# A change to a kernel

A Trainium2 kernel in raw Bass. Each change is traced through the code before it is run; then its result is given, and at the end why.

## The inputs

From the reference program:

~~~python
kernel_name = 'mk_audio_tower_d1_tok_audfeat1024_r4_a0508b'
~~~

The reference program's inputs, by name, type and shape:

~~~text
x: float32 [64, 125, 256]
L0_tok_Wd: float32 [512, 512]
L0_tok_bd: float32 [512]
L0_tok_Wp: float32 [256, 512]
L0_tok_bp: float32 [256]
L0_tok_gamma: float32 [256]
L0_tok_beta: float32 [256]
L0_attn_Wq: float32 [256, 256]
L0_attn_Wk: float32 [256, 256]
L0_attn_Wv: float32 [256, 256]
L0_attn_Wo: float32 [256, 256]
L0_attn_W_down_kv: float32 [256, 64]
L0_attn_W_up_k: float32 [64, 256]
L0_attn_W_up_v: float32 [64, 256]
L0_ffn_W1: float32 [4, 256, 1024]
L0_ffn_b1: float32 [4, 1024]
L0_ffn_W2: float32 [4, 1024, 256]
L0_ffn_b2: float32 [4, 256]
L0_ffn_Wu: float32 [256, 1]
L0_ffn_bu: float32 [1]
~~~

## The kernel

This version passes the check below. Parts that the changes do not touch are left out, as marked.

~~~python
from contextlib import ExitStack
import concourse.bass as bass
from concourse import mybir
F32 = mybir.dt.float32
F32R = mybir.dt.float32r
ALU = mybir.AluOpType
ACT = mybir.ActivationFunctionType
AX = mybir.AxisListType
P = 128
CLIPS, FRAMES, D = 64, 125, 256
S = FRAMES // 2
HALF = 64
TILES = CLIPS // 2
ROWS = 2 * S
PAIRS = TILES // 2
PC = 2 * ROWS
F2D = 2 * D
HEADS, DH, LAT = 16, 16, 64
HPQ = 4
FF, EXPERTS = 1024, 4
KD, KF, KT = D // P, F2D // P, FF // P
CHUNKS, TPC = 8, TILES // 8
# ... lines 23 to 29 left out
SLOTS = 3
FAST = 7
# ... lines 32 to 58 left out
def turned_groups(s):
    if s < FAST:
        return [KF * s + i for i in range(4)]
    g = KF * FAST + 2 * (s - FAST)
    return [g, None, None, g + 1] if g < GROUPS else [None] * 4
def y_tiles(s):
    if 1 <= s <= FAST:
        return 2 * s - 2, 2 * s - 1, None
    t = s + FAST - 2
    return None, None, t if 2 * FAST <= t < TILES else None
def y_before(s):
    return 0 if s < 1 else min(2 * (s - 1), 2 * FAST) if s <= FAST + 1 else max(2 * FAST, min(TILES, s + FAST - 2))
def unit_slots(s):
    if s < DENSE:
        a, d = 2 * (s - 8) + 1, 2 * (s - 7)
        return a if a > 0 else None, None, None, d if d >= 0 else None
# ... lines 75 to 81 stand in the diff
    if i < DENSE_UNIT:
        return 0
    return (0, 5)[i % 2] if i <= LINEAR else (0, 5, 6)[(i - LINEAR) % 3]
def f_before(i):
    return max((j for j in range(max(0, i - 3), i) if f_bank(j) == f_bank(i)), default=-1)
def build(nc, xT, wdT, bdT, wpT, bp, gamma, beta, wq_in, wkT, wvT, wo_in, wdown_in, wupk_in, wupv_in,
          w12, b1T_in, b2, wu, bu, c_ident, c_decay, c_headmask, c_gate, out):
    ctx = ExitStack()
    with ctx:
        def sem(name):
            return ctx.enter_context(nc.semaphore(name))
        def sb(name, shape, dt=F32, stack=None):
            return (stack or ctx).enter_context(nc.sbuf_tensor(name, shape, dt))
        x2_hi = [sb(f"x2_hi{i}", [P, KD, CW], F32R) for i in range(2)]
        x2_lo = [sb(f"x2_lo{i}", [P, KD, CW], F32R) for i in range(2)]
        resid = sb("resid", [P, TILES, D])
        we_hi = [sb("we_hi0", [P, 2 * WCOLS], F32R)]
        we_lo = [sb("we_lo0", [P, 2 * WCOLS], F32R)]
        fh_hi = sb("fh_hi", [P, SLOTS, 2 * TPC, HALF], F32R)
        fh_lo = sb("fh_lo", [P, SLOTS, 2 * TPC, HALF], F32R)
        ident = sb("ident_sb", [P, P])
# ... lines 103 to 113 left out
        psum = ctx.enter_context(nc.psum_tensor("psum", [P, 8, 512], F32))
# ... lines 115 to 131 left out
        pa = ExitStack()
# ... lines 133 to 142 left out
        wq_hi = sb("wq_hi", [P, KD, D], F32R, pa)
        wq_lo = sb("wq_lo", [P, KD, D], F32R, pa)
# ... lines 145 to 148 left out
        wupk2 = sb("wupk2", [P, D], F32R, pa)
# ... lines 150 to 156 left out
        decay = sb("decay", [P, S], stack=pa)
        headmask = sb("headmask", [P, HPQ], stack=pa)
        y_stats = sb("y_stats", [P, 6], stack=pa)
        y_mv = sb("y_mv", [P, 2], stack=pa)
        y_ve = sb("y_ve", [P, 1], stack=pa)
        y_rstd = sb("y_rstd", [P, 1], stack=pa)
        h0_stats = sb("h0_stats", [P, 2, 6], stack=pa)
        h0_mv = sb("h0_mv", [P, 2, 2], stack=pa)
        h0_ve = sb("h0_ve", [P, 2], stack=pa)
        h0_rstd = sb("h0_rstd", [P, 2], stack=pa)
        h1_stats = sb("h1_stats", [P, 6], stack=pa)
        h1_mv = sb("h1_mv", [P, 2], stack=pa)
        h1_ve = sb("h1_ve", [P, 1], stack=pa)
        h1_rstd = sb("h1_rstd", [P, 1], stack=pa)
        xn = sb("xn", [P, 2, D], stack=pa)
        xn2 = sb("xn2", [P, D], stack=pa)
        xnT_hi = sb("xnT_hi", [P, KD, PC], F32R, pa)
        xnT_lo = sb("xnT_lo", [P, KD, PC], F32R, pa)
# ... lines 175 to 188 stand in the diff
        pT_flat = pT[:, :, :].rearrange("p h q -> p (h q)")
        wq_raw, wo_raw = pT_flat[:, 0:KD * D], pT_flat[:, KD * D:2 * KD * D]
        pb = ExitStack()
        we_raw = sb("we_raw", [P, 2 * WCOLS], stack=pb)
        we_hi.append(sb("we_hi1", [P, 2 * WCOLS], F32R, pb))
        we_lo.append(sb("we_lo1", [P, 2 * WCOLS], F32R, pb))
        b2_b = sb("b2_b", [P, EXPERTS, D], stack=pb)
        pb.close()
        front_cols = 2 * KF * F2D + 3 * KF * PC + 4 * KF * 4 * HALF + 2 * KF * D + 2 * PC
        assert 3 * 2 * WCOLS + EXPERTS * D <= front_cols
        ps_xnT = psum[:, 2, :].rearrange("p (k j c) -> p k j c", k=KD, j=2)
        ps_lat = psum[:, 2, 0:PC]
        ps_qk = psum[:, 2, 0:KD * PC].rearrange("p (m c) -> p m c", m=KD)
        ps_sc = psum[:, 3:5, 0:2 * HPQ * S].rearrange("p b (m h k) -> p b m h k", m=KD, k=S)
        ps_sc_h = psum[:, 3:5, 0:2 * HPQ * S].rearrange("p b (h k) -> p b h k", k=S)
        ps_pT = psum[:, 3:5, :]
        ps_xT = psum[:, 6, 0:KD * P]
# ... lines 206 to 211 stand in the diff
        ld_first, ld_norm, ld_ident, ld_small, ld_we0, ld_b2 = (sem(s) for s in ("ld_first", "ld_norm", "ld_ident", "ld_small", "ld_we0", "ld_b2"))
        ld_we = [sem("ld_w1"), sem("ld_w2")]
        zeroed = sem("zeroed")
        wd_hi_ok, wd_lo_ok, wp_hi_ok, wp_lo_ok = (sem(s) for s in ("wd_hi_ok", "wd_lo_ok", "wp_hi_ok", "wp_lo_ok"))
        bias_hi_ok, bias_ok, wkv_ok, wkvd_sum, wkvd_hi_ok, wkvd_lo_ok = (sem(s) for s in ("bias_hi_ok", "bias_ok", "wkv_ok", "wkvd_sum", "wkvd_hi_ok", "wkvd_lo_ok"))
        wq_hi_ok, wq_lo_ok, wo_hi_ok, wo_lo_ok, wup_hi_ok, wup_lo_ok = (sem(s) for s in ("wq_hi_ok", "wq_lo_ok", "wo_hi_ok", "wo_lo_ok", "wup_hi_ok", "wup_lo_ok"))
        we0_hi_ok, we0_lo_ok, we_hi_ok, we_lo_ok = (sem(s) for s in ("we0_hi_ok", "we0_lo_ok", "we_hi_ok", "we_lo_ok"))
        x_in, x_hi_ok, x_lo_ok = sem("x_in"), sem("x_hi_ok"), sem("x_lo_ok")
        h_sum, h_ok, hT_hi_ok, hT_lo_ok = sem("h_sum"), sem("h_ok"), sem("hT_hi_ok"), sem("hT_lo_ok")
        y_sum, y_st_ok, y_mv_ok, y_ve_ok, y_rstd_ok = (sem(s) for s in ("y_sum", "y_st_ok", "y_mv_ok", "y_ve_ok", "y_rstd_ok"))
        y_cent, h0_ok = sem("y_cent"), sem("h0_ok")
# ... lines 223 to 233 stand in the diff
        x2_pair_back = [sem("x2_pair_back0"), sem("x2_pair_back1")]
        x2_back = [sem("x2_back0"), sem("x2_back1")]
        g_exp, g_step, w_ok = sem("g_exp"), sem("g_step"), sem("w_ok")
        f1_sum, f_ok, f_hi_ok, f_lo_ok, f2_sum = (sem(s) for s in ("f1_sum", "f_ok", "f_hi_ok", "f_lo_ok", "f2_sum"))
        y_added, b2_added, stored = sem("y_added"), sem("b2_added"), sem("stored")
        def after(eng, s, count):
            if count > 0:
                eng.wait_ge(s, count)
        def tile_in(n):
            return 0 <= n < TILES
        def tile_rows(t):
            return resid[:, t, :]
        def part(n):
            return slice(n * PW, (n + 1) * PW)
        def x_pair(s):
            if s < FAST:
# ... lines 250 to 252 left out
        def lat_pair(s):
            return (s - 3) // 2 if s % 2 and 0 <= (s - 3) // 2 < PAIRS else None
# ... lines 255 to 280 left out
        def _(sp):
# ... lines 282 to 295 left out
            sp.dma_start(ident[:, :], c_ident).then_inc(ld_ident, 16)
# ... lines 297 to 301 left out
            for half in range(2):
                sp.dma_start(wupk_raw[HALF * half:HALF * (half + 1), :], wupk_in).then_inc(ld_up, 16)
                sp.dma_start(wupv_raw[HALF * half:HALF * (half + 1), :], wupv_in).then_inc(ld_up, 16)
            load_x(2)
            sp.dma_start(wu_b[:, :], wu.partition_broadcast(P)).then_inc(ld_small, 16)
            sp.dma_start(neg_bu[:, :], bu.partition_broadcast(P)).then_inc(ld_small, 16)
            sp.dma_start(decay[:, :], c_decay).then_inc(ld_small, 16)
            sp.dma_start(headmask[:, :], c_headmask).then_inc(ld_small, 16)
            sp.dma_start(gate[:, :], c_gate).then_inc(ld_small, 16)
            sp.dma_start(b1T[:, :], b1T_in).then_inc(ld_small, 16)
# ... lines 312 to 322 left out
            def step(s):
# ... lines 324 to 330 left out
                if s % 2 and 0 <= p < PAIRS:
                    sp.wait_ge(x2_lo_ok, 2 * (p + 1))
                    cols = slice(PC * (p % 2), PC * (p % 2 + 1))
                    for i, t in enumerate((x2_hi[0], x2_lo[0])):
                        sp.dma_start(x2_dram[p // 2, i, :, :, cols], t[:, :, cols].bitcast(F32)).then_inc(x2_stored[p % 2], 16)
                if s == Y_END:
                    sp.wait_ge(y_sum, TILES)
# ... lines 338 to 347 left out
            def store(n):
# ... lines 349 to 352 left out
                for half in range(2):
                    for a, b in ((0, 48), (48, S)):
                        sp.dma_start(o[half, a:b], r[HALF * half + a:HALF * half + b, :, :]).then_inc(stored, 16)
# ... lines 356 to 377 left out
        def _(pool):
            nc.gpsimd.memset(hT_hi[:, :, :, :, S:].bitcast(F32), 0.0).then_inc(zeroed, 1)
            nc.gpsimd.memset(hT_lo[:, :, :, :, S:].bitcast(F32), 0.0).then_inc(zeroed, 1)
            nc.gpsimd.memset(bias2[:, :].bitcast(F32), 0.0).then_inc(zeroed, 1)
            nc.gpsimd.memset(ones[:, :].bitcast(F32), 1.0).then_inc(zeroed, 1)
            nc.gpsimd.memset(neg_half[:, :], -0.5).then_inc(zeroed, 1)
            nc.gpsimd.memset(eps[:, :], LN_EPS).then_inc(zeroed, 1)
            pool.wait_ge(zeroed, 6)
            def split_x(p):
                pool.wait_ge(x_hi_ok, p + 1)
                nc.gpsimd.tensor_tensor(x_lo[:, :, :].rearrange("p k c -> p (k c)"), x_raw[:, :, :].rearrange("p k c -> p (k c)"),
                                        x_hi[:, :, :].rearrange("p k c -> p (k c)").bitcast(F32), ALU.subtract).then_inc(x_lo_ok, 1)
# ... lines 390 to 392 left out
                pool.wait_ge(y_ve_ok, t + 1)
                nc.gpsimd.tensor_tensor(y_rstd[:, :], y_ve[:, :], neg_half[:, 0:1], ALU.pow).then_inc(y_rstd_ok, 1)
            def hidden_lo(gi):
                if gi is None:
                    return
                p, g = divmod(gi, KF)
# ... lines 399 to 411 stand in the diff
                                        ALU.subtract).then_inc(we0_lo_ok, 1)
            def split_we(e, i):
                pool.wait_ge(we_hi_ok, PARTS * (e - 1) + i + 1)
# ... lines 415 to 421 stand in the diff
                if s == 0:
                    split_x(0)
                    hidden_lo(turned[0])
                    nc.gpsimd.memset(lat_hi[:, :, S:].bitcast(F32), 0.0).then_inc(zeroed, 1)
                    nc.gpsimd.memset(lat_lo[:, :, S:].bitcast(F32), 0.0).then_inc(zeroed, 1)
# ... lines 427 to 434 stand in the diff
                    pool.wait_ge(clip_ok, n4 + 1)
                    nc.gpsimd.tensor_tensor(probs[:, n4 % 2, :, 0:S], probs[:, n4 % 2, :, 0:S],
                                            decay[:, :].unsqueeze(1).broadcast_to([P, HEADS, S]), ALU.mult).then_inc(decay_ok, 1)
# ... lines 438 to 449 stand in the diff
                if tile_in(n5):
                    pool.wait_ge(h1_mv_ok, n5 + 1)
                    nc.gpsimd.tensor_tensor(h1_ve[:, :], h1_mv[:, 1:2], eps[:, 0:1], ALU.add).then_inc(h1_ve_ok, 1)
                    pool.wait_ge(h1_ve_ok, n5 + 1)
                    nc.gpsimd.tensor_tensor(h1_rstd[:, :], h1_ve[:, :], neg_half[:, 0:1], ALU.pow).then_inc(h1_rstd_ok, 1)
                hidden_lo(turned[2])
                p = norm_pair(s)
                if p is not None:
# ... lines 458 to 477 left out
        def _(act):
            def split_wd(g):
                act.wait_ge(ld_wd[g], 16)
                nc.scalar.activation(wdT_hi[:, g, :, :].rearrange("p k c -> p (k c)"), wd_raw[:, g, :], ACT.Copy).then_inc(wd_hi_ok, 1)
            def split_x(p):
                act.wait_ge(x_in, 16 * (p + 1))
                after(act, h_sum, KF * p)
                nc.scalar.activation(x_hi[:, :, :].rearrange("p k c -> p (k c)"), x_raw[:, :, :].rearrange("p k c -> p (k c)"),
                                     ACT.Copy).then_inc(x_hi_ok, 1)
            def split_wp():
                act.wait_ge(ld_wp, 16)
                for i in range(2):
                    nc.scalar.activation(wpT_hi[:, 2 * i:2 * i + 2, :].rearrange("p a d -> p (a d)"),
                                         wp_raw[:, 2 * i * D:(2 * i + 2) * D], ACT.Copy).then_inc(wp_hi_ok, 1)
                act.wait_ge(zeroed, 6)
                act.wait_ge(ld_bias, 32)
                for row in (0, 32):
                    nc.scalar.activation(bias2[row:row + 1, :], bp_raw[row:row + 1, :], ACT.Copy).then_inc(bias_hi_ok, 1)
            def split_att():
                act.wait_ge(wkvd_sum, 1)
                for d in range(2):
                    nc.scalar.activation(wkvd_hi[:, :, d, :], ps_wkvd, ACT.Copy).then_inc(wkvd_hi_ok, 1)
                act.wait_ge(ld_att, 32)
                nc.scalar.activation(wq_hi[:, :, :].rearrange("p a b -> p (a b)"), wq_raw, ACT.Copy).then_inc(wq_hi_ok, 1)
                nc.scalar.activation(wo_hi[:, :, :].rearrange("p a b -> p (a b)"), wo_raw, ACT.Copy).then_inc(wo_hi_ok, 1)
                act.wait_ge(ld_up, 64)
                nc.scalar.activation(wupk2[:, :], wupk_raw, ACT.Copy).then_inc(wup_hi_ok, 1)
                nc.scalar.activation(wupv2[:, :], wupv_raw, ACT.Copy).then_inc(wup_hi_ok, 1)
            def hidden(gi):
# ... lines 507 to 511 left out
                nc.scalar.activation(hT[:, gi % 2, :], psum[:, h_bank(gi), 0:PC], ACT.Tanh, bias=bd_sb[:, g:g + 1]).then_inc(h_ok, 1)
                act.wait_ge(h_ok, gi + 1)
                after(act, y_sum, 2 * p - 2)
                nc.scalar.activation(hT_hi[:, p % 2, g, :, 0:S], hT[:, gi % 2, :].rearrange("p (b t) -> p b t", t=S),
                                     ACT.Copy).then_inc(hT_hi_ok, 1)
            def ffn_hidden(i):
# ... lines 518 to 531 left out
                nc.scalar.activation(fh_hi[:, i % SLOTS, :, 0:S], ps_f_clips(i), ACT.Copy).then_inc(f_hi_ok, 1)
            def split_we0(i):
                act.wait_ge(ld_we0, 16 if i < PARTS // 2 else 32)
                nc.scalar.activation(we_hi[0][:, part(i)], we_raw0[:, part(i % (PARTS // 2))], ACT.Copy).then_inc(we0_hi_ok, 1)
            def split_we(e, i):
                act.wait_ge(ld_we[2 * i // PARTS], 16 * e)
                nc.scalar.activation(we_hi[e % 2][:, part(i)], we_raw[:, part(i)], ACT.Copy).then_inc(we_hi_ok, 1)
            def step(s):
                n3, n4, n5, n6 = s - 3, s - 4, s - 5, s - 6
# ... lines 541 to 544 left out
                if tile_in(n6):
                    act.wait_ge(xn2_turned, n6 + 1)
# ... lines 547 to 550 left out
                    nc.scalar.activation(
                        x2_hi[0][:, :, x2_half(n6)].rearrange("p k (b t) -> p k b t", b=2),
                        ps_xT.rearrange("p (k b t) -> p k b t", k=KD, b=2)[:, :, :, 0:S], ACT.Copy).then_inc(x2_hi_ok, 1)
# ... lines 554 to 556 left out
                if p is not None:
                    act.wait_ge(lat_sum, p + 1)
                    if p == 0:
                        act.wait_ge(zeroed, 13)
                    nc.scalar.activation(lat_hi[:, :, 0:S], ps_lat.rearrange("p (b t) -> p b t", t=S), ACT.Copy).then_inc(lat_hi_ok, 1)
                p = turn_pair(s)
                if p is not None:
                    act.wait_ge(xn_turned, p + 1)
                    nc.scalar.activation(xnT_hi[:, :, :].rearrange("p k (b t) -> p k b t", t=S),
                                         ps_xnT.rearrange("p k j (b t) -> p k (j b) t", b=2)[:, :, :, 0:S], ACT.Copy).then_inc(xnT_hi_ok, 1)
                ffn_hidden(ua)
                if tile_in(n5):
                    act.wait_ge(p_turned, n5 + 1)
                    if n5 == 0:
                        act.wait_ge(wq_lo_ok, 1)
                        act.wait_ge(wo_lo_ok, 1)
                    after(act, pv_sum, n5)
# ... lines 574 to 585 stand in the diff
                if s == 0:
                    split_wd(2)
# ... lines 588 to 597 stand in the diff
                if tile_in(n3):
                    act.wait_ge(v_sum, n3 + 1)
                    after(act, pv_sum, n3 - 1)
                    pv = ps_v.rearrange("p (h e d) -> p h e d", h=HEADS // 2, e=2)
                    for clip in range(2):
                        for par in range(2):
                            last = nc.scalar.activation(
                                v_bd[HALF * par:HALF * (par + 1), n3 % 2, :, clip, par, :],
# ... lines 606 to 613 stand in the diff
                    split_wp()
                if gate_pair(s) is not None:
                    p = gate_pair(s)
                    act.wait_ge(logit_ok, 2 * (p + 1))
                    if p == 0:
                        act.wait_ge(bu_ok, 1)
                    col = 2 * (p % 2)
                    nc.scalar.activation(u_exp[:, :], logit[:, col:col + 2], ACT.Exp, bias=neg_bu[:, 0:1], scale=-1.0).then_inc(g_exp, 1)
# ... lines 622 to 629 left out
                if s in (DENSE - 2, DENSE - 1):
                    if s == DENSE - 2:
                        act.wait_ge(y_sum, TILES)
# ... lines 633 to 651 left out
        def _(dve):
            def split_wd(g):
                dve.wait_ge(wd_hi_ok, g + 1)
                nc.vector.tensor_tensor(wdT_lo[:, g, :, :].rearrange("p k c -> p (k c)"), wd_raw[:, g, :],
                                        wdT_hi[:, g, :, :].rearrange("p k c -> p (k c)").bitcast(F32), ALU.subtract).then_inc(wd_lo_ok, 1)
            def split_wp():
                for i in range(2):
                    dve.wait_ge(wp_hi_ok, i + 1)
                    nc.vector.tensor_tensor(wpT_lo[:, 2 * i:2 * i + 2, :].rearrange("p a d -> p (a d)"), wp_raw[:, 2 * i * D:(2 * i + 2) * D],
                                            wpT_hi[:, 2 * i:2 * i + 2, :].rearrange("p a d -> p (a d)").bitcast(F32), ALU.subtract).then_inc(wp_lo_ok, 1)
                dve.wait_ge(bias_hi_ok, 2)
                nc.vector.tensor_tensor(bias2[32:33, :], bp_raw[32:33, :], bias2[32:33, :].bitcast(F32), ALU.subtract).then_inc(bias_ok, 1)
# ... lines 664 to 666 left out
            def split_att():
                for d in range(2):
                    dve.wait_ge(wkvd_hi_ok, 2)
                    nc.vector.tensor_tensor(wkvd_lo[:, :, d, :], ps_wkvd, wkvd_hi[:, :, d, :].bitcast(F32), ALU.subtract).then_inc(wkvd_lo_ok, 1)
                dve.wait_ge(wq_hi_ok, 1)
                nc.vector.tensor_tensor(wq_lo[:, :, :].rearrange("p a b -> p (a b)"), wq_raw,
                                        wq_hi[:, :, :].rearrange("p a b -> p (a b)").bitcast(F32), ALU.subtract).then_inc(wq_lo_ok, 1)
                dve.wait_ge(wo_hi_ok, 1)
                nc.vector.tensor_tensor(wo_lo[:, :, :].rearrange("p a b -> p (a b)"), wo_raw,
                                        wo_hi[:, :, :].rearrange("p a b -> p (a b)").bitcast(F32), ALU.subtract).then_inc(wo_lo_ok, 1)
                dve.wait_ge(wup_hi_ok, 2)
                for w2, raw in ((wupk2, wupk_raw), (wupv2, wupv_raw)):
                    nc.vector.tensor_tensor(w2[HALF:P, :], raw[HALF:P, :], w2[HALF:P, :].bitcast(F32), ALU.subtract).then_inc(wup_lo_ok, 1)
            def ffn_lo(i):
# ... lines 681 to 683 left out
                nc.vector.tensor_tensor(fh_lo[:, i % SLOTS, :, 0:S], ps_f_clips(i), fh_hi[:, i % SLOTS, :, 0:S].bitcast(F32),
                                        ALU.subtract).then_inc(f_lo_ok, 1)
            def add_output(n):
# ... lines 687 to 691 left out
                for j in range(TILES_OF[n]):
                    t = t0 + j
                    nc.vector.scalar_tensor_tensor(out=tile_rows(t), in0=ps_e(n)[:, j, :], scalar=w_gate[:, e, t:t + 1], in1=tile_rows(t),
                                                   op0=ALU.mult, op1=ALU.add).then_inc(y_added, 1)
            def add_bias(n, e, done):
# ... lines 697 to 700 left out
                for j in range(TPC):
                    t = first_tile(n) + j
                    nc.vector.scalar_tensor_tensor(out=tile_rows(t), in0=b2_b[:, e, :], scalar=w_gate[:, e, t:t + 1], in1=tile_rows(t),
                                                   op0=ALU.mult, op1=ALU.add).then_inc(b2_added, 1)
            def gate_weights(p):
# ... lines 706 to 715 left out
                nc.vector.tensor_tensor(w_gate[:, :, 2 * p:2 * p + 2], w_step[:, :, :],
                                        u[:, :].unsqueeze(1).broadcast_to([P, EXPERTS, 2]), ALU.mult).then_inc(w_ok, 1)
            def y_center(t):
# ... lines 719 to 732 left out
                nc.vector.scalar_tensor_tensor(out=tile_rows(t), in0=ps_y, scalar=y_mv[:, 0:1], in1=gamma_b[:, :],
                                               op0=ALU.subtract, op1=ALU.mult).then_inc(y_cent, 1)
            def y_scale(t):
# ... lines 736 to 738 left out
                dve.wait_ge(y_cent, t + 1)
                nc.vector.scalar_tensor_tensor(out=tile_rows(t), in0=tile_rows(t), scalar=y_rstd[:, 0:1], in1=beta_b[:, :],
                                               op0=ALU.mult, op1=ALU.add).then_inc(h0_ok, 1)
            def step(s):
                n4, n5, n6 = s - 4, s - 5, s - 6
# ... lines 744 to 752 left out
                if tile_in(n4):
                    dve.wait_ge(sc_sum, n4 + 1)
                    if n4 == 0:
                        dve.wait_ge(zeroed, 13)
# ... lines 757 to 759 left out
                if tile_in(n6):
                    dve.wait_ge(x2_hi_ok, n6 + 1)
                    nc.vector.tensor_tensor(
                        x2_lo[0][:, :, x2_half(n6)].rearrange("p k (b t) -> p k b t", b=2),
                        ps_xT.rearrange("p (k b t) -> p k b t", k=KD, b=2)[:, :, :, 0:S],
                        x2_hi[0][:, :, x2_half(n6)].rearrange("p k (b t) -> p k b t", b=2).bitcast(F32), ALU.subtract).then_inc(x2_lo_ok, 1)
                p = lat_pair(s)
                if p is not None:
                    dve.wait_ge(lat_hi_ok, p + 1)
                    nc.vector.tensor_tensor(lat_lo[:, :, 0:S], ps_lat.rearrange("p (b t) -> p b t", t=S), lat_hi[:, :, 0:S].bitcast(F32),
                                            ALU.subtract).then_inc(lat_lo_ok, 1)
                p = turn_pair(s)
                if p is not None:
                    dve.wait_ge(xnT_hi_ok, p + 1)
                    nc.vector.tensor_tensor(xnT_lo[:, :, :].rearrange("p k (b t) -> p k b t", t=S),
                                            ps_xnT.rearrange("p k j (b t) -> p k (j b) t", b=2)[:, :, :, 0:S],
                                            xnT_hi[:, :, :].rearrange("p k (b t) -> p k b t", t=S).bitcast(F32), ALU.subtract).then_inc(xnT_lo_ok, 1)
                if tile_in(n6):
                    if n6 == 0:
                        dve.wait_ge(ld_small, 16 * 6)
                        nc.vector.tensor_scalar(neg_bu[:, :], neg_bu[:, :], -1.0, None, ALU.mult).then_inc(bu_ok, 1)
                    col = n6 % TPC
                    if n6 % 2 == 0:
                        after(dve, g_exp, n6 // 2 - 1)
                    dve.wait_ge(xn2_ok, n6 + 1)
                    dve.wait_ge(xn2_turned, n6 + 1)
                    nc.vector.tensor_tensor_reduce(xn2[:, :], xn2[:, :], wu_b[:, :], 1.0, 0.0, ALU.mult, ALU.add,
# ... lines 787 to 791 left out
                if tile_in(n4):
                    dve.wait_ge(decay_ok, n4 + 1)
                    nc.vector.tensor_reduce(row_max[:, :], probs[:, n4 % 2, :, 0:S], AX.X, ALU.max).then_inc(max_ok, 1)
                y_scale(y1)
                if tile_in(n4):
                    dve.wait_ge(max_ok, n4 + 1)
                    nc.vector.tensor_tensor(probs[:, n4 % 2, :, 0:S], probs[:, n4 % 2, :, 0:S], row_max[:, :].unsqueeze(2).broadcast_to([P, HEADS, S]),
                                            ALU.subtract).then_inc(shift_ok, 1)
# ... lines 800 to 817 stand in the diff
                if tile_in(n5):
                    dve.wait_ge(at_sum, n5 + 1)
                    nc.vector.tensor_tensor(tile_rows(n5), ps_at, tile_rows(n5), ALU.add).then_inc(h1_ok, 1)
                    dve.wait_ge(h1_ok, n5 + 1)
                    nc.vector.bn_stats(h1_stats[:, :], tile_rows(n5)).then_inc(h1_st_ok, 1)
                    dve.wait_ge(h1_st_ok, n5 + 1)
                    nc.vector.bn_aggr(h1_mv[:, :], h1_stats[:, :]).then_inc(h1_mv_ok, 1)
                y_scale(ym)
                if tile_in(n5):
                    dve.wait_ge(h1_rstd_ok, n5 + 1)
                    nc.vector.tensor_scalar(xn2[:, :], tile_rows(n5), h1_mv[:, 0:1], h1_rstd[:, 0:1],
                                            ALU.subtract, ALU.mult).then_inc(xn2_ok, 1)
                ffn_lo(uc)
                if gate_pair(s) is not None:
                    gate_weights(gate_pair(s))
                p = norm_pair(s)
                if p is not None:
# ... lines 835 to 841 left out
                if p is not None:
                    dve.wait_ge(h0_rstd_ok, p + 1)
                    after(dve, xn_turned, p)
                    for j in range(2):
                        nc.vector.tensor_scalar(xn[:, j, :], tile_rows(2 * p + j), h0_mv[:, j, 0:1], h0_rstd[:, j:j + 1],
                                                ALU.subtract, ALU.mult).then_inc(xn_ok, 1)
# ... lines 848 to 862 left out
        def _(pe):
            def split_product(dst, lhs_hi, lhs_lo, rhs_hi, rhs_lo, first, last):
                nc.tensor.matmul(dst, lhs_hi, rhs_hi, start=first, stop=False)
                nc.tensor.matmul(dst, lhs_hi, rhs_lo, start=False, stop=False)
                return nc.tensor.matmul(dst, lhs_lo, rhs_hi, start=False, stop=last)
            def hidden(gi, ys):
                if gi is None:
                    return
                p, g = divmod(gi, KF)
                after(pe, h_ok, gi - 1 if gi < KF * FAST else gi)
                if gi >= KF * FAST:
                    after(pe, y_cent, ys)
# ... lines 875 to 877 left out
                for k in range(KF):
                    last = split_product(psum[:, h_bank(gi), 0:PC], wdT_hi[:, g, k, :], wdT_lo[:, g, k, :], x_hi[:, k, :], x_lo[:, k, :],
                                         k == 0, k == KF - 1)
                last.then_inc(h_sum, 1)
            def front_end(t, hs):
                if t is None:
# ... lines 884 to 890 stand in the diff
                    pe.wait_ge(wp_lo_ok, 2)
                    pe.wait_ge(bias_ok, 1)
                ps_y = psum[:, y_bank(t), 0:D]
                hi, lo = ([h[:, p % 2, k, 2 * (t % 2):2 * (t % 2) + 2, :].rearrange("p b t -> p (b t)") for k in range(KF)]
                          for h in (hT_hi, hT_lo))
                nc.tensor.matmul(ps_y, ones[:, :], bias2[:, :], start=True, stop=False)
                for k in range(KF):
                    last = split_product(ps_y, hi[k], lo[k], wpT_hi[:, k, :], wpT_lo[:, k, :], False, k == KF - 1)
                last.then_inc(y_sum, 1)
            def first_layer(i):
                if i is None:
                    return
                n, e, pair, c, f = unit(i)
                after(pe, f_lo_ok, f_before(i) + 1)
                if f == 0:
# ... lines 906 to 909 left out
                    else:
                        pe.wait_ge(x2_lo_ok, 2 * (c + 1))
# ... lines 912 to 925 left out
            def second_layer(i):
# ... lines 927 to 938 left out
                for g in range(2 if pair else 1):
                    ft = 2 * f + g if pair else f
                    for j in range(TILES_OF[n]):
                        b = (2 * g + j) * 2 if pair else 2 * j
                        hi = fh_hi[:, i % SLOTS, b:b + 2, :].rearrange("p b t -> p (b t)")
                        lo = fh_lo[:, i % SLOTS, b:b + 2, :].rearrange("p b t -> p (b t)")
                        last = split_product(ps_e(n)[:, j, :], hi, lo, w_hi[:, ft, :], w_lo[:, ft, :],
                                             ft == 0 and j % 2 == 0, ft == KT - 1 and j % 2 == 1)
                last.then_inc(f2_sum, 1)
            def step(s):
                n3, n4, n5, n6 = s - 3, s - 4, s - 5, s - 6
# ... lines 950 to 953 left out
                if s == 2:
                    pe.wait_ge(wkv_ok, 1)
                    pe.wait_ge(ld_down, 16)
                    for i in range(KD):
                        for j in range(KD):
                            last = nc.tensor.matmul(ps_wkvd[:, i, :], wkv[:, j, i * P:(i + 1) * P], wdown[:, j, :], start=(j == 0), stop=(j == KD - 1))
# ... lines 960 to 966 stand in the diff
                            for clip in range(2):
# ... lines 968 to 974 stand in the diff
                    after(pe, v_ok, min(n3, TILES))
                    if n6 == 0:
                        pe.wait_ge(wkvd_lo_ok, 2)
                    for k in range(KD):
                        last = nc.tensor.transpose(ps_xT[:, k * P:(k + 1) * P], xn2[:, k * P:(k + 1) * P], ident[:, :])
                    last.then_inc(xn2_turned, 1)
                p = lat_pair(s)
                if p is not None:
                    pe.wait_ge(xnT_lo_ok, p + 1)
                    if p == 0:
                        pe.wait_ge(wkvd_lo_ok, 2)
                    for k in range(KD):
                        last = split_product(ps_lat, wkvd_hi[:, k, :, :].rearrange("p d c -> p (d c)"), wkvd_lo[:, k, :, :].rearrange("p d c -> p (d c)"),
                                             xnT_hi[:, k, :], xnT_lo[:, k, :], k == 0, k == KD - 1)
                    last.then_inc(lat_sum, 1)
# ... lines 990 to 996 stand in the diff
                        for k in range(KD):
                            last = nc.tensor.transpose(ps_xnT[:, k, j, :], xn[:, j, k * P:(k + 1) * P], ident[:, :])
                    last.then_inc(xn_turned, 1)
                front_end(y0, min(KF * s, GROUPS))
                first_layer(ua)
                if tile_in(n5):
                    pe.wait_ge(probs_ok, n5 + 1)
                    after(pe, clip_ok, min(n4 + 1, TILES))
                    for h in range(HEADS // 2):
# ... lines 1006 to 1022 stand in the diff
                if tile_in(n5):
                    pe.wait_ge(pT_ok, n5 + 1)
                    pe.wait_ge(v_ok, n5 + 1)
# ... lines 1026 to 1060 stand in the diff
                    pe.wait_ge(oT_lo_ok, n5 + 1)
                    if n5 == 0:
                        pe.wait_ge(wo_lo_ok, 1)
                    for k in range(KD):
                        last = split_product(ps_at, oT_hi[:, k, :], oT_lo[:, k, :], wo_hi[:, k, :], wo_lo[:, k, :], k == 0, k == KD - 1)
                    last.then_inc(at_sum, 1)
                hidden(turned[2], 0)
# ... lines 1068 to 1084 left out
def constants():
# ... lines 1086 to 1088 left out
    headmask = (row[:, None] // DH == np.arange(HPQ)[None, :]).astype(np.float32)
# ... lines 1090 to 1124 left out
~~~

## The check

Each version is built for the chip and then run in the instruction-level simulator with its race detector on. The run must end, and the outputs must be finite and agree with the reference within bounds. A version can fail by a data race, a semaphore race, a deadlock, NaN or inf, wrong values, a read of memory that it has not written, or a refusal by the build. The simulator fills memory that was never written with NaN and refuses most reads of bytes that still belong to an earlier tile.

## Change 1, to the kernel above

~~~diff
--- before.py
+++ after.py
@@ -75,7 +75,7 @@
     a = DENSE_UNIT + 4 * (s - DENSE)
     return a, a + 1, a + 2, a + 3
 def y_bank(t):
-    return 0 if t < 2 * (FAST - 1) else 5
+    return 5 if t >= 2 * (FAST - 1) else 7 if t % 2 and t < 8 else 0
 def h_bank(gi):
     return 5 if gi >= KF * FAST or gi % 2 == 0 else 1
 def f_bank(i):
@@ -175,14 +175,16 @@
         lat_hi = sb("lat_hi", [P, 4, HALF], F32R, pa)
         lat_lo = sb("lat_lo", [P, 4, HALF], F32R, pa)
         q_sb = sb("q_sb", [P, KD, 4, HALF], stack=pa)
-        k_cp = sb("k_cp", [P, 2, KD, ROWS], stack=pa)
-        k_exp = sb("k_exp", [P, 2 * KD, HPQ, S], stack=pa)
+        k_exp = sb("k_exp", [P, KD, 4, HPQ, S], stack=pa)
         v_bd = sb("v_bd", [P, 2, HEADS // 2, 2, 2, DH], stack=pa)
         row_max = sb("row_max", [P, HEADS], stack=pa)
         row_sum = sb("row_sum", [P, HEADS], stack=pa)
         row_inv = sb("row_inv", [P, HEADS], stack=pa)
         probs = sb("probs", [P, 2, HEADS, HALF], stack=pa)
         pT = sb("pT", [P, HEADS // 2, P], stack=pa)
+        inv_x = sb("inv_x", [P, KD, 2, HPQ, DH], stack=pa)
+        inv_T = sb("inv_T", [P, KD, P], stack=pa)
+        oT = sb("oT", [P, KD, P], stack=pa)
         oT_hi = sb("oT_hi", [P, KD, P], F32R, pa)
         oT_lo = sb("oT_lo", [P, KD, P], F32R, pa)
         pa.close()
@@ -206,6 +208,7 @@
         ps_v = psum[:, 6, 0:D]
         ps_wkvd = psum[:, 6, 0:KD * LAT].rearrange("p (a b) -> p a b", a=KD)
         ps_oT = psum[:, 7, 0:KD * P].rearrange("p (m c) -> p m c", m=KD)
+        ps_inv = psum[:, 6, 0:KD * P].rearrange("p (m c) -> p m c", m=KD)
         ps_at = psum[:, 7, 0:D]
         ld_wd = [sem(f"ld_wd{k}") for k in range(KF)]
         ld_wp, ld_kv, ld_down, ld_up, ld_bias, ld_att = (sem(s) for s in ("ld_wp", "ld_kv", "ld_down", "ld_up", "ld_bias", "ld_att"))
@@ -223,11 +226,12 @@
         h0_st_ok, h0_mv_ok, h0_ve_ok, h0_rstd_ok = sem("h0_st_ok"), sem("h0_mv_ok"), sem("h0_ve_ok"), sem("h0_rstd_ok")
         xn_ok, xn_turned, xnT_hi_ok, xnT_lo_ok = sem("xn_ok"), sem("xn_turned"), sem("xnT_hi_ok"), sem("xnT_lo_ok")
         lat_sum, lat_hi_ok, lat_lo_ok = sem("lat_sum"), sem("lat_hi_ok"), sem("lat_lo_ok")
-        q_sum, q_ok, k_sum, k_cp_ok, k_exp_ok = (sem(s) for s in ("q_sum", "q_ok", "k_sum", "k_cp_ok", "k_exp_ok"))
+        q_sum, q_ok, k_sum, k_exp_ok = (sem(s) for s in ("q_sum", "q_ok", "k_sum", "k_exp_ok"))
         v_sum, v_ok = sem("v_sum"), sem("v_ok")
         sc_sum, clip_ok, decay_ok, max_ok, shift_ok = (sem(s) for s in ("sc_sum", "clip_ok", "decay_ok", "max_ok", "shift_ok"))
-        exp_ok, sum_ok, inv_ok, probs_ok, p_turned, pT_ok = (sem(s) for s in ("exp_ok", "sum_ok", "inv_ok", "probs_ok", "p_turned", "pT_ok"))
-        pv_sum, oT_hi_ok, oT_lo_ok = (sem(s) for s in ("pv_sum", "oT_hi_ok", "oT_lo_ok"))
+        probs_ok, sum_ok, inv_ok, p_turned, pT_ok = (sem(s) for s in ("probs_ok", "sum_ok", "inv_ok", "p_turned", "pT_ok"))
+        inv_x_ok, inv_turned, inv_T_ok = (sem(s) for s in ("inv_x_ok", "inv_turned", "inv_T_ok"))
+        pv_sum, oT_ok, oT_hi_ok, oT_lo_ok = (sem(s) for s in ("pv_sum", "oT_ok", "oT_hi_ok", "oT_lo_ok"))
         at_sum, h1_ok, h1_st_ok, h1_mv_ok, h1_ve_ok, h1_rstd_ok = (sem(s) for s in ("at_sum", "h1_ok", "h1_st_ok", "h1_mv_ok", "h1_ve_ok", "h1_rstd_ok"))
         xn2_ok, xn2_turned, x2_hi_ok, x2_lo_ok, logit_ok, bu_ok = (sem(s) for s in ("xn2_ok", "xn2_turned", "x2_hi_ok", "x2_lo_ok", "logit_ok", "bu_ok"))
         x2_stored = [sem("x2_stored0"), sem("x2_stored1")]
@@ -399,13 +403,6 @@
                 pool.wait_ge(hT_hi_ok, gi + 1)
                 nc.gpsimd.tensor_tensor(hT_lo[:, p % 2, g, :, 0:S], hT[:, gi % 2, :].rearrange("p (b t) -> p b t", t=S),
                                         hT_hi[:, p % 2, g, :, 0:S].bitcast(F32), ALU.subtract).then_inc(hT_lo_ok, 1)
-            def expand_k(n):
-                pool.wait_ge(k_cp_ok, n // 2 + 1)
-                after(pool, sc_sum, n)
-                nc.gpsimd.tensor_tensor(k_exp[:, :, :, :],
-                                        k_cp[:, n % 2, :, :].rearrange("p m (b t) -> p (m b) t", b=2).unsqueeze(2).broadcast_to([P, 2 * KD, HPQ, S]),
-                                        headmask[:, :].unsqueeze(1).unsqueeze(3).broadcast_to([P, 2 * KD, HPQ, S]),
-                                        ALU.mult).then_inc(k_exp_ok, 1)
             def split_we0(i):
                 pool.wait_ge(we0_hi_ok, i + 1)
                 nc.gpsimd.tensor_tensor(we_lo[0][:, part(i)], we_raw0[:, part(i % (PARTS // 2))], we_hi[0][:, part(i)].bitcast(F32),
@@ -415,7 +412,7 @@
                 nc.gpsimd.tensor_tensor(we_lo[e % 2][:, part(i)], we_raw[:, part(i)], we_hi[e % 2][:, part(i)].bitcast(F32),
                                         ALU.subtract).then_inc(we_lo_ok, 1)
             def step(s):
-                n3, n4, n5 = s - 3, s - 4, s - 5
+                n4, n5 = s - 4, s - 5
                 turned = turned_groups(s)
                 if s and x_pair(s) is not None:
                     split_x(x_pair(s))
@@ -427,8 +424,6 @@
                     nc.gpsimd.memset(q_sb[:, :, :, S:], 0.0).then_inc(zeroed, 1)
                     nc.gpsimd.memset(v_bd[:, :, :, :, :, :], 0.0).then_inc(zeroed, 1)
                     nc.gpsimd.memset(probs[:, :, :, S:], 0.0).then_inc(zeroed, 1)
-                    nc.gpsimd.memset(fh_hi[:, :, :, S:].bitcast(F32), 0.0).then_inc(zeroed, 1)
-                    nc.gpsimd.memset(fh_lo[:, :, :, S:].bitcast(F32), 0.0).then_inc(zeroed, 1)
                 if s == 3:
                     pool.wait_ge(ld_small, 16 * 6)
                 if tile_in(n4):
@@ -438,12 +433,11 @@
                 for t in y_tiles(s)[:2]:
                     if t is not None:
                         y_norm(t)
-                if s % 2 == 0 and tile_in(n3):
-                    expand_k(n3)
                 if s:
                     hidden_lo(turned[0])
-                if s % 2 and tile_in(n3):
-                    expand_k(n3)
+                if tile_in(n5):
+                    pool.wait_ge(oT_hi_ok, n5 + 1)
+                    nc.gpsimd.tensor_tensor(oT_lo[:, :, :], oT[:, :, :], oT_hi[:, :, :].bitcast(F32), ALU.subtract).then_inc(oT_lo_ok, 1)
                 hidden_lo(turned[1])
                 if y_tiles(s)[2] is not None:
                     y_norm(y_tiles(s)[2])
@@ -574,12 +568,13 @@
                     for b in range(2):
                         last = nc.scalar.activation(pT[:, 4 * b:4 * b + 4, :].rearrange("p h q -> p (h q)"), ps_pT[:, b, :], ACT.Copy)
                     last.then_inc(pT_ok, 1)
-                p = lat_pair(s)
-                if p is not None:
-                    act.wait_ge(k_sum, p + 1)
-                    after(act, k_exp_ok, 2 * p)
-                    nc.scalar.activation(k_cp[:, :, :, :].rearrange("p j m c -> p m j c"),
-                                         ps_qk.rearrange("p m (j c) -> p m j c", j=2), ACT.Copy).then_inc(k_cp_ok, 1)
+                    act.wait_ge(inv_turned, n5 + 1)
+                    after(act, oT_ok, n5)
+                    nc.scalar.activation(inv_T[:, :, :], ps_inv, ACT.Copy).then_inc(inv_T_ok, 1)
+                if lat_pair(s) is not None:
+                    act.wait_ge(q_sum, lat_pair(s) + 1)
+                    after(act, sc_sum, min(n4 + 1, TILES))
+                    nc.scalar.activation(q_sb[:, :, :, 0:S], ps_qk.rearrange("p m (b t) -> p m b t", t=S), ACT.Copy).then_inc(q_ok, 1)
                 if s == 0:
                     act.wait_ge(ld_first, 16)
                 hidden(turned[0])
@@ -588,10 +583,11 @@
                 ffn_hidden(ub)
                 if tile_in(n4):
                     act.wait_ge(shift_ok, n4 + 1)
-                    nc.scalar.activation(probs[:, n4 % 2, :, 0:S], probs[:, n4 % 2, :, 0:S], ACT.Exp).then_inc(exp_ok, 1)
+                    nc.scalar.activation(probs[:, n4 % 2, :, 0:S], probs[:, n4 % 2, :, 0:S], ACT.Exp).then_inc(probs_ok, 1)
                 if tile_in(n5):
-                    act.wait_ge(pv_sum, n5 + 1)
-                    nc.scalar.activation(oT_hi[:, :, :], ps_oT, ACT.Copy).then_inc(oT_hi_ok, 1)
+                    act.wait_ge(oT_ok, n5 + 1)
+                    after(act, at_sum, n5)
+                    nc.scalar.activation(oT_hi[:, :, :], oT[:, :, :], ACT.Copy).then_inc(oT_hi_ok, 1)
                 hidden(turned[1])
                 if s == 0:
                     split_wd(3)
@@ -606,8 +602,13 @@
                                 pv[HALF * clip:HALF * (clip + 1), :, par, :], ACT.Copy)
                     last.then_inc(v_ok, 1)
                 if lat_pair(s) is not None:
-                    act.wait_ge(q_sum, lat_pair(s) + 1)
-                    nc.scalar.activation(q_sb[:, :, :, 0:S], ps_qk.rearrange("p m (b t) -> p m b t", t=S), ACT.Copy).then_inc(q_ok, 1)
+                    act.wait_ge(k_sum, lat_pair(s) + 1)
+                    if s == 3:
+                        act.wait_ge(ld_small, 16 * 6)
+                    for h in range(HPQ):
+                        last = nc.scalar.activation(k_exp[:, :, :, h, :].rearrange("p m b t -> p (m b) t"),
+                                                    ps_qk.rearrange("p m (b t) -> p (m b) t", t=S), ACT.Copy, scale=headmask[:, h:h + 1])
+                    last.then_inc(k_exp_ok, 1)
                 ffn_hidden(uc)
                 hidden(turned[2])
                 if s == 0:
@@ -800,18 +801,17 @@
                 ffn_lo(ub)
                 if s < DENSE and s % 2 == 0 and s >= 10:
                     add_output((s - 10) // 2)
+                if tile_in(n5):
+                    dve.wait_ge(pv_sum, n5 + 1)
+                    dve.wait_ge(inv_T_ok, n5 + 1)
+                    after(dve, oT_lo_ok, n5)
+                    nc.vector.tensor_tensor(oT[:, :, :], ps_oT, inv_T[:, :, :], ALU.mult).then_inc(oT_ok, 1)
                 if tile_in(n4):
-                    dve.wait_ge(exp_ok, n4 + 1)
+                    dve.wait_ge(probs_ok, n4 + 1)
                     nc.vector.tensor_reduce(row_sum[:, :], probs[:, n4 % 2, :, 0:S], AX.X, ALU.add).then_inc(sum_ok, 1)
-                if tile_in(n5):
-                    dve.wait_ge(oT_hi_ok, n5 + 1)
-                    nc.vector.tensor_tensor(oT_lo[:, :, :], ps_oT, oT_hi[:, :, :].bitcast(F32), ALU.subtract).then_inc(oT_lo_ok, 1)
-                if tile_in(n4):
                     dve.wait_ge(sum_ok, n4 + 1)
+                    after(dve, inv_turned, n4)
                     nc.vector.reciprocal(row_inv[:, :], row_sum[:, :]).then_inc(inv_ok, 1)
-                    dve.wait_ge(inv_ok, n4 + 1)
-                    nc.vector.tensor_tensor(probs[:, n4 % 2, :, 0:S], probs[:, n4 % 2, :, 0:S], row_inv[:, :].unsqueeze(2).broadcast_to([P, HEADS, S]),
-                                            ALU.mult).then_inc(probs_ok, 1)
                 if s >= DENSE:
                     add_output(unit(ua)[0])
                 y_center(ym)
@@ -884,7 +884,7 @@
                     return
                 p = t // 2
                 pe.wait_ge(hT_lo_ok, KF * (p + 1))
-                after(pe, y_cent, t)
+                after(pe, y_cent, t - 1 if t < 8 else t)
                 if y_bank(t) == 5:
                     pe.wait_ge(h_ok, hs)
                 if t == 0:
@@ -960,7 +960,7 @@
                     last.then_inc(wkvd_sum, 1)
                 if tile_in(n4):
                     pe.wait_ge(q_ok, n4 // 2 + 1)
-                    pe.wait_ge(k_exp_ok, n4 + 1)
+                    pe.wait_ge(k_exp_ok, n4 // 2 + 1)
                     after(pe, pT_ok, n5)
                     for m in range(KD):
                         for odd in range(2):
@@ -968,7 +968,7 @@
                                 rows = slice(HALF * odd, HALF * (odd + 1))
                                 last = nc.tensor.matmul(ps_sc[HALF * clip:HALF * (clip + 1), odd, m, :, :].rearrange("p h k -> p (h k)"),
                                                         q_sb[rows, m, 2 * (n4 % 2) + clip, :],
-                                                        k_exp[rows, 2 * m + clip, :, :].rearrange("p h k -> p (h k)"), start=True, stop=True)
+                                                        k_exp[rows, m, 2 * (n4 % 2) + clip, :, :].rearrange("p h k -> p (h k)"), start=True, stop=True)
                     last.then_inc(sc_sum, 1)
                 if tile_in(n6):
                     pe.wait_ge(xn2_ok, n6 + 1)
@@ -990,7 +990,7 @@
                 p = turn_pair(s)
                 if p is not None:
                     pe.wait_ge(xn_ok, 2 * p + 2)
-                    after(pe, q_ok, p)
+                    after(pe, k_exp_ok, p)
                     if p == 0:
                         pe.wait_ge(ld_ident, 16)
                     for j in range(2):
@@ -1006,17 +1006,23 @@
                         last = nc.tensor.transpose(ps_pT[:, h // 4, (h % 4) * P:(h % 4 + 1) * P],
                                                    probs[:, n5 % 2, 2 * h:2 * h + 2, :].rearrange("p e k -> p (e k)"), ident[:, :])
                     last.then_inc(p_turned, 1)
+                    pe.wait_ge(inv_ok, n5 + 1)
+                    after(pe, x2_lo_ok, min(n6 + 1, TILES))
+                    after(pe, v_ok, min(n3, TILES))
+                    for m in range(KD):
+                        last = nc.tensor.transpose(ps_inv[:, m, :], row_inv[:, :].rearrange("p (o m h) -> p m o h", m=KD, o=2)[:, m, :, :].unsqueeze(3).broadcast_to([P, 2, HPQ, DH]), ident[:, :])
+                    last.then_inc(inv_turned, 1)
                 front_end(y1, min(KF * s, GROUPS))
                 p = lat_pair(s)
                 if p is not None:
                     pe.wait_ge(lat_lo_ok, p + 1)
                     if p == 0:
-                        pe.wait_ge(wup_lo_ok, 2)
+                        pe.wait_ge(wq_lo_ok, 1)
                     for m in range(KD):
-                        for i, t in enumerate((lat_hi, lat_lo)):
-                            last = nc.tensor.matmul(ps_qk[:, m, :].rearrange("p (b t) -> p b t", t=S), wupk2[:, m * P:(m + 1) * P], t[:, :, 0:S],
-                                                    start=(i == 0), stop=(i == 1))
-                    last.then_inc(k_sum, 1)
+                        for k in range(KD):
+                            last = split_product(ps_qk[:, m, :], wq_hi[:, k, m * P:(m + 1) * P], wq_lo[:, k, m * P:(m + 1) * P],
+                                                 xnT_hi[:, k, :], xnT_lo[:, k, :], k == 0, k == KD - 1)
+                    last.then_inc(q_sum, 1)
                 hidden(turned[0], y_before(s + 1) if s == FAST else y_before(s))
                 first_layer(ub)
                 second_layer(None if ua is None else ua - 1)
@@ -1026,35 +1032,34 @@
                     after(pe, h1_ok, n5)
                     for m in range(KD):
                         for clip in range(2):
+                            cols = slice(HALF * clip, HALF * (clip + 1))
                             for j in range(HEADS // 4):
-                                odd, hp = divmod(j, 2)
-                                h = 4 * odd + 2 * m + hp
-                                last = nc.tensor.matmul(ps_oT[32 * j:32 * (j + 1), m, HALF * clip:HALF * (clip + 1)],
-                                                        v_bd[:, n5 % 2, 4 * m + j, clip, :, :].rearrange("p e d -> p (e d)"),
-                                                        pT[:, h, HALF * clip:HALF * (clip + 1)], start=True, stop=True)
+                                last = nc.tensor.matmul(ps_oT[32 * j:32 * (j + 1), m, cols], v_bd[:, n5 % 2, 4 * m + j, clip, :, :].rearrange("p e d -> p (e d)"),
+                                                        pT[:, 4 * (j // 2) + 2 * m + j % 2, cols], start=True, stop=True)
                     last.then_inc(pv_sum, 1)
                 if tile_in(n3):
                     pe.wait_ge(lat_lo_ok, n3 // 2 + 1)
                     after(pe, x2_lo_ok, min(n6 + 1, TILES))
+                    after(pe, inv_T_ok, n5 + 1)
                     j = n3 % 2
                     if n3 == 0:
                         pe.wait_ge(wup_lo_ok, 2)
                     for i, t in enumerate((lat_hi, lat_lo)):
                         last = nc.tensor.matmul(ps_v, t[:, 2 * j:2 * j + 2, :].rearrange("p b t -> p (b t)"), wupv2[:, :], start=(i == 0), stop=(i == 1))
                     last.then_inc(v_sum, 1)
+                p = lat_pair(s)
+                if p is not None:
+                    pe.wait_ge(q_ok, p + 1)
+                    if p == 0:
+                        pe.wait_ge(wup_lo_ok, 2)
+                    for m in range(KD):
+                        for i, t in enumerate((lat_hi, lat_lo)):
+                            last = nc.tensor.matmul(ps_qk[:, m, :].rearrange("p (b t) -> p b t", t=S), wupk2[:, m * P:(m + 1) * P], t[:, :, 0:S],
+                                                    start=(i == 0), stop=(i == 1))
+                    last.then_inc(k_sum, 1)
                 hidden(turned[1], 0)
                 if dense:
                     second_layer(ua)
-                p = lat_pair(s)
-                if p is not None:
-                    pe.wait_ge(k_cp_ok, p + 1)
-                    if p == 0:
-                        pe.wait_ge(wq_lo_ok, 1)
-                    for m in range(KD):
-                        for k in range(KD):
-                            last = split_product(ps_qk[:, m, :], wq_hi[:, k, m * P:(m + 1) * P], wq_lo[:, k, m * P:(m + 1) * P],
-                                                 xnT_hi[:, k, :], xnT_lo[:, k, :], k == 0, k == KD - 1)
-                    last.then_inc(q_sum, 1)
                 front_end(ym, turned[0] + 1 if turned[0] is not None else GROUPS)
                 first_layer(uc)
                 if tile_in(n5):
~~~

### Trace

1. The diff, hunk by hunk.
- `y_bank`: odd tiles below 8 move from bank 0 to bank 7.
- Buffers: `k_cp` goes. `k_exp` becomes [P, KD, 4, HPQ, S]. `inv_x`, `inv_T` and `oT` are new.
- `ps_inv`: a new view of bank 6, shared with `ps_v`, `ps_xT` and `ps_wkvd`.
- Semaphores: `k_cp_ok` and `exp_ok` go. `inv_x_ok`, `inv_turned`, `inv_T_ok` and `oT_ok` arrive.
- Pool: `expand_k` goes, both `fh_hi`/`fh_lo` pad memsets go with their `zeroed` increments, and the `oT_lo` subtraction arrives.
- ACT: `inv_T` copy, earlier `q_sb` copy, exp increments `probs_ok`, `oT_hi` reads `oT`, `k_exp` is made by four scaled copies.
- DVE: `oT` = `ps_oT` * `inv_T`; the normalisation of `probs` goes.
- PE: `y_cent` count loosened, scores read the new `k_exp`, transposes of `row_inv`, q before k in bank 2.

2. `y_bank` with `after(pe, y_cent, t - 1 if t < 8 else t)`. At s = 1, t = 0 uses bank 0 and t = 1 uses bank 7. At s = 2, t = 2 waits for `y_cent` 1, so tile 0 has left bank 0. t = 3 waits for 2, so tile 1 has left bank 7. At s = 4, t = 7 is the last in bank 7. The first `ps_oT` write comes at s = 5; can it meet tile 7? `front_end(y0)` for t = 8 precedes it on PE and waits for `y_cent` 8, which covers tile 7.

3. Bank 2 and `k_exp`, pair p at s = 3 + 2p. PE writes q after `lat_lo_ok` p+1; ACT copies it to `q_sb` after `sc_sum` reaches min(s-3, 32) = 2p, so every score of tiles up to 2p-1 has finished reading `q_sb` and `k_exp`. PE writes k only after `q_ok` p+1. ACT then writes `k_exp`, incrementing once per pair, and scores wait for `k_exp_ok` n4//2 + 1. For tile 0 that is 1; for tile 31 it is 16. The next transposes into bank 2 wait for `k_exp_ok` p+1. `headmask` is a loaded [P, 1] scale, covered at s = 3 by `ld_small` 96. This ordering holds.

4. Bank 6. The `row_inv` transpose waits for `x2_lo_ok` and `v_ok`, so earlier readers of the bank are done. `ps_v` then waits for `inv_T_ok` n5+1. At the tail there is no `ps_v`; does `ps_xT` at the next step meet the ACT read of `ps_inv`? Its `xn2_ok` follows `h1_ok`, `at_sum`, `oT_lo_ok` and `oT_ok`, and the DVE product waits for `inv_T_ok` n5+1. That chain orders them.

5. The late normalisation. `row_inv` is rewritten after `inv_turned` n4. The view has index 8o + 4m + h, expanded by 16, giving partition 64o + 16h + d after the transpose. Output block j of `ps_oT` takes j//2 as o and 32(j % 2) + 16e + d inside it, the same heads. `oT` is rewritten after `oT_lo_ok` n5, and the Pool subtraction waits for `oT_hi_ok`, which follows the ACT read of `oT`. `oT_hi` is rewritten after `at_sum` n5, and `oT_lo` follows that same chain. The DVE product has one PSUM input, as the Trainium skill's PSUM page allows. The Pool operands are all SBUF. The transpose's input has three free dimensions with a zero step; the Trainium skill does not say that this operand form is refused.

6. Space. `k_cp` frees 1984 bytes per partition, `k_exp` grows from 3968 to 7936, and the three new tensors add 3072: net 5056. The total cannot be formed from the printed lines. `inv_x` and `inv_x_ok` are never used, which harms nothing beyond space.

7. `zeroed`. The Pool preamble increments it six times: `hT_hi`, `hT_lo`, `bias2`, `ones`, `neg_half`, `eps`. Step 0 formerly added `lat_hi`, `lat_lo`, `q_sb`, `v_bd`, `probs`, `fh_hi`, `fh_lo`: seven, total 13. Now it adds five, total 11. Were the waits lowered too? ACT still has `if p == 0:` / `act.wait_ge(zeroed, 13)` before the first `lat_hi` copy, and DVE still has `dve.wait_ge(zeroed, 13)` at n4 == 0. Neither line is in any hunk. The printed increments made exactly 13 before, which matches the constant. Some lines of the Pool block are left out, but no printed line adds the missing two.

8. Following that wait. At s = 3, `lat_pair(3)` is 0. PE finishes `ps_lat` and increments `lat_sum` to 1. ACT passes that, then waits for `zeroed` 13 with the count at 11 for good. `lat_hi_ok` never rises, so DVE stops at `lat_hi_ok` 1, `lat_lo_ok` never rises, and PE stops at `lat_lo_ok` 1 before the q product. Pool and SP then run out of inputs. Nothing ACT is waiting on can be produced by the stalled engines, since no later printed Pool instruction touches `zeroed`.

9. The other consequence of the removed memsets. `second_layer` reads `fh_hi[:, i % SLOTS, b:b + 2, :]` over all 64 columns per clip, while ACT and DVE write only `0:S`, 62 of them. Columns 62 and 63 now have no printed writer, so those reads would take never-written bytes. `unit_slots` yields the first units around s = 7 or 8, later than the stall at s = 3, so this fault would not be reached.

10. Ranking. The wait for 13 with only 11 increments is certain on every schedule and is met at s = 3; the unwritten `fh` pads come later. A refusal over the broadcast transpose or space has no printed ground. The forecast is that the run stops with ACT waiting on `zeroed`, the other engines behind it.

Verdict before the run: it deadlocks (chance of passing: 4 in 100).

### Result

The version was refused by the build.

~~~text
AssertionError: matmul: the stationary operand (lhsT) lowers to [[16, 128], [8, 2], [1, 4], [0, 16]], which must be a [K, M] pattern with exactly one free dimension (got 4 dims including the partition dim); slice or rearrange lhsT so its free dims merge (the compiler back end: "RHS AP can only have one free dimension")
  line 1127, in kernel: build(nc, *args)
  line 862, in build: @block.tensor
  line 1079, in _: step(s)
  line 1013, in step: last = nc.tensor.transpose(ps_inv[:, m, :], row_inv[:, :].rearrange("p (o m h) -> p m o h", m=KD, o=2)[:, m, :, :].unsqueeze(3).broadcast_to([P, 2, HPQ, DH]), ident[:, :])
~~~

## Trying a fix

The build refuses `lhsT` in the PE transpose of `row_inv`. Head 8o + 4m + h, sliced at m and expanded by `DH`, lowers to [16, 128] for the partitions and free dims [8, 2], [1, 4], [0, 16]. Three free dims cannot merge, and one is allowed; step 5 let this pass. The repair needs the 128 values per m laid out so that their free dims merge into one. The unused `inv_x` has that shape, and `inv_x_ok` can order it. DVE already makes `row_inv` after `inv_turned` n4, so its copies there also find `inv_x` free. Behind the refusal stands the fault of steps 7 to 9: the removed `fh_hi` and `fh_lo` memsets leave `zeroed` at 11 against waits for 13 and the pads unwritten. Restoring both cures both; lowering the count would not.

~~~diff
--- before.py
+++ after.py
@@ -425,4 +425,6 @@
                     nc.gpsimd.memset(v_bd[:, :, :, :, :, :], 0.0).then_inc(zeroed, 1)
                     nc.gpsimd.memset(probs[:, :, :, S:], 0.0).then_inc(zeroed, 1)
+                    nc.gpsimd.memset(fh_hi[:, :, :, S:].bitcast(F32), 0.0).then_inc(zeroed, 1)
+                    nc.gpsimd.memset(fh_lo[:, :, :, S:].bitcast(F32), 0.0).then_inc(zeroed, 1)
                 if s == 3:
                     pool.wait_ge(ld_small, 16 * 6)
@@ -813,4 +815,7 @@
                     after(dve, inv_turned, n4)
                     nc.vector.reciprocal(row_inv[:, :], row_sum[:, :]).then_inc(inv_ok, 1)
+                    dve.wait_ge(inv_ok, n4 + 1)
+                    for m in range(KD):
+                        nc.vector.tensor_copy(inv_x[:, m, :, :, :], row_inv[:, :].rearrange("p (o m h) -> p m o h", m=KD, o=2)[:, m, :, :].unsqueeze(3).broadcast_to([P, 2, HPQ, DH])).then_inc(inv_x_ok, 1)
                 if s >= DENSE:
                     add_output(unit(ua)[0])
@@ -1007,9 +1012,9 @@
                                                    probs[:, n5 % 2, 2 * h:2 * h + 2, :].rearrange("p e k -> p (e k)"), ident[:, :])
                     last.then_inc(p_turned, 1)
-                    pe.wait_ge(inv_ok, n5 + 1)
+                    pe.wait_ge(inv_x_ok, KD * (n5 + 1))
                     after(pe, x2_lo_ok, min(n6 + 1, TILES))
                     after(pe, v_ok, min(n3, TILES))
                     for m in range(KD):
-                        last = nc.tensor.transpose(ps_inv[:, m, :], row_inv[:, :].rearrange("p (o m h) -> p m o h", m=KD, o=2)[:, m, :, :].unsqueeze(3).broadcast_to([P, 2, HPQ, DH]), ident[:, :])
+                        last = nc.tensor.transpose(ps_inv[:, m, :], inv_x[:, m, :, :, :].rearrange("p o h d -> p (o h d)"), ident[:, :])
                     last.then_inc(inv_turned, 1)
                 front_end(y1, min(KF * s, GROUPS))
~~~

Each transpose now reads 128 contiguous columns of `inv_x`, one free dim. Two copies per tile make `inv_x_ok` 2(n5 + 1), and `inv_turned` guards both `row_inv` and `inv_x` against the next tile. `inv_x` was already allocated, so no space is added, and `zeroed` reaches 13 again. The remaining risk is the bank 7 use by odd y tiles, whose readers are partly left out, or another ordering that the refusal hid. A pass is likely. Chance of passing: 80 in 100.

The patched version passed the check.

The run confirms the two parts together: the build accepts the transposes of `inv_x`, and the run ends with correct values. Neither part was tested alone, so the run does not itself show that the stall on `zeroed` or the unwritten pads would have come next; the patched version was not run on a chip. The patch cures the fault for the check. It keeps the late normalisation and gives up the removal of the two memsets.

## Why change 1 failed

The rule comes from the build: outside the DoubleRow modes, a stationary operand must lower to a pattern with exactly one free dimension. These neighbouring free dimensions do not merge into one, because the outer step does not equal the inner step times the inner count; here 8 is not 1 × 4, and 1 is not 0 × 16. Before the change `row_inv` went only into an elementwise DVE product with `probs`, which needs no such merge.

For the fault behind it, a wait for at least a count passes only if the program's increments add up to at least that count. The two `fh` memsets supplied both the missing increments and the zeros in the pads.

On a chip. The build refuses this version, so no program exists and nothing reaches a chip.

The trace in hindsight. Step 5 counted the free dimensions correctly but let the operand through without testing it against a rule, and step 10 repeated that a refusal had "no printed ground". The printed code gave a hint: the neighbouring transpose merges its dimensions with `"p e k -> p (e k)"`, and the `v_bd` stationary operand does so with `"p e d -> p (e d)"`. Step 6 was right that `inv_x` is unused, but did not ask what it was for: its shape [P, KD, 2, HPQ, DH] is exactly the dense form that PE needed.

Steps 7 to 9 named the second fault, and by the printed lines the count holds. It was not run, since the build ended first, and the patched version restores the two memsets. Ranking the run-time stall first was wrong, because a build refusal precedes it.

To carry over. When a change feeds a strided or broadcast view to a matmul or transpose, write out the [step, count] pairs of the stationary operand and check that its free dimensions merge into one.
